# A change to a kernel

A Trainium2 kernel in raw Bass. Each change is traced through the code before it is run; then its result is given, and at the end why.

## The inputs

From the reference program:

~~~python
kernel_name = 'mk_decoder_preln_d2_seqx_r8_749c0c'
~~~

The reference program's inputs, by name, type and shape:

~~~text
x: float32 [4, 256, 256]
ctx_2048: float32 [4, 256, 256]
mask_BxS2_ik0: int32 [4, 256]
L0_attn_Wq: float32 [256, 32, 64]
L0_attn_bq: float32 [32, 64]
L0_attn_Wk: float32 [256, 8, 64]
L0_attn_bk: float32 [8, 64]
L0_attn_Wv: float32 [256, 8, 64]
L0_attn_bv: float32 [8, 64]
L0_attn_Wo: float32 [32, 64, 256]
L0_attn_bo: float32 [256]
L0_attn_sinks: float32 [32]
L0_xattn_Wq: float32 [256, 256]
L0_xattn_bq: float32 [256]
L0_xattn_Wk: float32 [256, 256]
L0_xattn_bk: float32 [256]
L0_xattn_Wv: float32 [256, 256]
L0_xattn_bv: float32 [256]
L0_xattn_Wo: float32 [256, 256]
L0_xattn_bo: float32 [256]
L0_xattn_ln_gamma: float32 [256]
L0_xattn_ln_beta: float32 [256]
L0_xattn_residual_scale: float32 []
L0_ffn_router_weight: float32 [8, 256]
L0_ffn_gate_up_proj: float32 [8, 352, 256]
L0_ffn_down_proj: float32 [8, 256, 176]
L0_ffn_sh_gate_w: float32 [704, 256]
L0_ffn_sh_up_w: float32 [704, 256]
L0_ffn_sh_down_w: float32 [256, 704]
L0_ffn_shared_gate_w: float32 [1, 256]
L1_attn_wq: float32 [2048, 256]
L1_attn_bq: float32 [2048]
L1_attn_wk: float32 [2048, 256]
L1_attn_bk: float32 [2048]
L1_attn_wv: float32 [2048, 256]
L1_attn_bv: float32 [2048]
L1_attn_wo: float32 [256, 2048]
L1_attn_bo: float32 [256]
L1_attn_ln_g: float32 [256]
L1_attn_ln_b: float32 [256]
L1_xattn_Wh: float32 [2, 128, 128]
L1_xattn_wg_w: float32 [256, 256]
L1_xattn_wo_w: float32 [256, 256]
L1_xattn_gn_gamma: float32 [256]
L1_xattn_gn_beta: float32 [256]
L1_ffn_W_q: float32 [256, 128]
L1_ffn_keys: float32 [2, 64, 64]
L1_ffn_down_embed: float32 [512, 256]
L1_ffn_up_embed: float32 [512, 256]
L1_ffn_gate_w: float32 [256, 1024]
L1_ffn_up_w: float32 [256, 1024]
L1_ffn_down_w: float32 [1024, 256]
~~~

## The kernel

This version passes the check below. Parts that the changes do not touch are left out, as marked.

~~~python
from contextlib import ExitStack
import numpy as np
import concourse.bass as bass
import concourse.mybir as mybir
from concourse.alu_op_type import AluOpType as ALU
F32 = mybir.dt.float32
F32R = mybir.dt.float32r
BF16 = mybir.dt.bfloat16
U32 = mybir.dt.uint32
ACT = mybir.ActivationFunctionType
AX = mybir.AxisListType
P = 128
B, S, D = 4, 256, 256
T = B * S
NT = T // P
KD = D // P
NC = 512
NH2 = T // NC
LN_EPS = 1e-5
A0_G, A0_R, A0_D, A0_WIN = 8, 4, 64, 128
A0_PAIRS = A0_R // 2
# ... lines 22 to 25 left out
A0_U = B * 2 * A0_PAIRS
# ... lines 27 to 47 left out
class Kernel:
# ... lines 49 to 52 left out
        self.xT = self.sb(ctx, "xT", [P, KD, T])
# ... lines 54 to 66 left out
    def fetch(self, eng, src, *groups):
        for group in groups:
            for name, shape, _ in AHEAD[group]:
                tile = self.tile[name]
                where = src[name] if name in src else src[name[:-1]][int(name[-1])]
                eng.dma_start(tile[tuple([slice(None)] * len(shape))], where).then_inc(self.arrived[group], 16)
    def wait(self, eng, group):
        eng.wait_ge(self.arrived[group], 16 * len(AHEAD[group]))
    def sb(self, ctx, name, shape, dt=F32):
        return ctx.enter_context(self.nc.sbuf_tensor("sb_" + name, shape, dt))
    def ps(self, ctx, name, n=NC):
        return ctx.enter_context(self.nc.psum_tensor(name, [P, n], F32))
    def sem(self, name):
        s = self.nc.alloc_semaphore(name=name)
        self.sems.append(s)
        return s
# ... lines 83 to 86 left out
def spread(column, *dims):
    p = column.shape[0]
    if len(dims) == 1:
        return column.to_broadcast([p, dims[0]])
    return column.rearrange("p (o n) -> p o n", o=1).to_broadcast([p, *dims])
def high_of(nc, out, x):
    return nc.scalar.copy(out, x)
def low_of(nc, out, x, high):
    return nc.vector.tensor_tensor(out, x, high, ALU.subtract)
def split_product(nc, out, a, b, start, stop, **kw):
    for i, (p, q) in enumerate(((1, 0), (0, 1), (0, 0))):
        ins = nc.tensor.matmul(out, a[p], b[q], start=start and i == 0, stop=stop and i == 2, **kw)
    return ins
HALF = NT // 2
# ... lines 101 to 109 left out
def row_scale(nc, dve, k, src, dst, rstd_ready, turn, half, out_sem):
    dve.wait_ge(rstd_ready, root_ready(turn, half))
    for t in range(half * HALF, (half + 1) * HALF):
        nc.vector.tensor_scalar(dst[:, t, :], src[:, t, :], k.mv[:, t, 0:1], k.rstd[:, t:t + 1],
                                ALU.subtract, ALU.mult).then_inc(out_sem, 1)
def row_scale_by(nc, dve, k, src, by, plus, mid, dst, done, rstd_ready, turn, half, mid_sem, count, out_sem):
    tiles = range(half * HALF, (half + 1) * HALF)
    dve.wait_ge(done, (turn * 2 + half + 1) * 2 * HALF)
    for t in tiles:
        nc.vector.scalar_tensor_tensor(out=mid[:, t, :], in0=src[:, t, :], scalar=k.mv[:, t, 0:1], in1=by(t),
                                       op0=ALU.subtract, op1=ALU.mult).then_inc(mid_sem, 1)
    dve.wait_ge(rstd_ready, root_ready(turn, half))
    for n, t in enumerate(tiles):
        dve.wait_ge(mid_sem, count + n + 1)
        nc.vector.scalar_tensor_tensor(out=dst[:, t, :], in0=mid[:, t, :], scalar=k.rstd[:, t:t + 1], in1=plus(t),
                                       op0=ALU.mult, op1=ALU.add).then_inc(out_sem, 1)
def norm_rows(nc, dve, k, src, dst, done, rstd_ready, turn, out_sem):
    for half in range(2):
        row_stats(nc, dve, k, src, done, turn, half)
    for half in range(2):
# ... lines 130 to 132 left out
def inverse_root(nc, pool, k, done, rstd_ready, turn, eps=LN_EPS, halves=range(2)):
    for half in halves:
        cols = slice(half * HALF, (half + 1) * HALF)
        pool.wait_ge(done, (turn * 2 + half + 1) * 2 * HALF)
        nc.gpsimd.tensor_scalar(k.ve[:, cols], k.mv[:, cols, 1], eps, None, ALU.add).then_inc(rstd_ready, 1)
        pool.wait_ge(rstd_ready, root_ready(turn, half) - 1)
        nc.gpsimd.tensor_tensor(k.rstd[:, cols], k.ve[:, cols], k.minus_half[:, cols], ALU.pow).then_inc(rstd_ready, 1)
def turn_rows(nc, pe, k, banks, xn_ready, base, turned):
    per = NC // P
    for h in range(NH2):
        for t in range(per):
            pe.wait_ge(xn_ready, base + h * per + t + 1)
            for d in range(KD):
                last = nc.tensor.transpose(banks[d * NH2 + h][:, t * P:(t + 1) * P],
                                           k.xn[:, h * per + t, d * P:(d + 1) * P], k.tile["ident"][:, :])
        last.then_inc(turned, 1)
def attention_0(nc, k, src):
    with ExitStack() as ctx:
# ... lines 151 to 173 stand in the diff
        den = sb("den", [P, 2, A0_R])
        O = [sb(f"O{i}", [P, A0_R, A0_D]) for i in range(2)]
        OT = [parts(f"OT{i}", [P, 2 * P]) for i in range(2)]
        pp = k.ps(ctx, "a0_pp")
        pS = [k.ps(ctx, f"a0_pS{i}") for i in range(2)]
        pT = k.ps(ctx, "a0_pT")
# ... lines 180 to 182 left out
        turn_banks = [pS[0], pS[1], pT, pOT]
        v_banks = [pS[0], pS[1], pO[0], pO[1]]
        sem = lambda name: k.sem("a0_" + name)
        wv_in, w_in, wo_in = sem("wv_in"), [sem("w_in0"), sem("w_in1")], [sem("wo_in0"), sem("wo_in1")]
        ln, xn_ready, turned, xT_ready = sem("ln"), sem("xn_ready"), sem("turned"), sem("xT_ready")
        proj, proj_used, roped, chunk = sem("proj"), sem("proj_used"), sem("roped"), sem("chunk")
        kr_done, valued, v_ready, ns_ready = sem("kr_done"), sem("valued"), sem("v_ready"), sem("ns_ready")
        scored, maxed, probs, turnedP, PT_ready = (sem("scored"), sem("maxed"), sem("probs"),
                                                   sem("turnedP"), sem("PT_ready"))
        pvd, shifted, es_ready, den_ready, O_ready = (sem("pvd"), sem("shifted"), sem("es_ready"),
                                                      sem("den_ready"), sem("O_ready"))
        turnedO, OT_ready, projected, added = sem("turnedO"), sem("OT_ready"), sem("projected"), sem("added")
# ... lines 195 to 203 stand in the diff
                for s in range(2):
                    step(i * 2 + (1 + s), (1 + s) % 2)
            last()
        def halves(G, par):
            if isinstance(G, int):
                return 16 * (G // 2 + 1)
            return G * 8 + (16 - 8 * par)
        def part_of(tile, j):
            return tile[:, j // NH2, (j % NH2) * NC:(j % NH2 + 1) * NC]
        block = ctx.enter_context(nc.Block())
        @block.sync
        def _(sp):
            xr = src["x"].rearrange("(t p) d -> p t d", p=P)
            for t in range(NT):
# ... lines 218 to 224 stand in the diff
            sp.dma_start(wo[1][:, :, :], src["a0_wo"][1]).then_inc(wo_in[1], 16)
            k.fetch(sp, src, "ctx", "x0", "m0")
# ... lines 227 to 233 stand in the diff
                    sp.dma_start(wo[s][:, :, :], src["a0_wo"][bass.ds(g, 1)].rearrange("g p c n -> p (g c) n"))\
                        .then_inc(wo_in[s], 16)
        @block.gpsimd
        def _(pool):
            nc.gpsimd.memset(v[:, :, :, A0_D:A0_D + 1], 1.0).then_inc(ones_set, 1)
            set_exponent(nc, k, rstd_ready)
# ... lines 240 to 261 stand in the diff
                nc.gpsimd.tensor_tensor(part[1][:, :], whole, part[0][:, :], ALU.subtract).then_inc(done, 1)
            def w_low(G, par):
# ... lines 264 to 280 stand in the diff
                act.wait_ge(w_in[par], halves(G, par))
                if not (isinstance(G, int) and G < 2):
                    act.wait_ge(proj, (G - 1) * NCH)
                high_of(nc, ws[par][0][:, :], w[par][:, 0:A0_NQ + A0_NK]).then_inc(w_high, 1)
            def wo_to_high(G, par):
                act.wait_ge(wo_in[par], halves(G, par))
                if not (isinstance(G, int) and G < 2):
                    act.wait_ge(projected, (G - 1) * NT)
# ... lines 289 to 295 stand in the diff
            def exps(G, par, u):
                U = G * A0_U + u
                act.wait_ge(maxed, U + 1)
                if not (isinstance(G, int) and G == 0 and u < 4):
                    act.wait_ge(turnedP, U - 3)
                for h in range(2):
                    out = nc.scalar.activation(Pm[u % 4][:, h, :], nS[u % 2][:, h, :], ACT.Exp,
# ... lines 303 to 305 left out
            def evac_PT(G, u):
                U = G * A0_U + u
                act.wait_ge(turnedP, U + 1)
                nc.scalar.copy(PT[u % 2][:, :, :, :].rearrange("p h c q -> p (h c q)"), pT[:, :])\
                    .then_inc(PT_ready, 1)
            def sink_exps(G, j):
                act.wait_ge(shifted, G * NT + j + 1)
                nc.scalar.activation(es[j % 4][:, :], ds[:, j % 2, :], ACT.Exp).then_inc(es_ready, 1)
# ... lines 314 to 319 stand in the diff
                wo_to_high(G, par)
                for u in range(A0_U):
                    if u >= 2 or not first:
                        evac_PT(G if u >= 2 else G - 1, (u - 2) % A0_U)
                    if u % 2 == 0 and (u >= 6 or not first):
                        evac_OT(G if u >= 6 else G - 1, (u // 2 - 3) % NT)
# ... lines 326 to 331 stand in the diff
                    evac_PT(A0_G - 1, u - 2)
                if u % 2 == 0:
                    evac_OT(A0_G - 1, u // 2 - 3)
        @block.vector
        def _(dve):
            dve.wait_ge(k.x_in, 16 * NT)
            norm_rows(nc, dve, k, k.x, k.xn, ln, rstd_ready, 0, xn_ready)
            for i, j in enumerate((0, 2, 1, 3)):
# ... lines 340 to 346 stand in the diff
                nc.vector.tensor_tensor(k.x[:, t, :], k.x[:, t, :], bo[:, :], ALU.add).then_inc(bo_in, 1)
            dve.wait_ge(bo_in, NT)
            def rope(G, par, c):
                n = c % 2
                bias = w[par][:, A0_W - A0_NB + c // 2:A0_W - A0_NB + c // 2 + 1]
                dve.wait_ge(w_in[par], halves(G, par))
                dve.wait_ge(proj, G * NCH + c + 1)
                if not (isinstance(G, int) and G == 0 and c < 2):
                    dve.wait_ge(chunk, G * NCH + (c - 1))
                a = pp[:, :].rearrange("p (b s) -> p b s", b=2)
                lo, hi = slice(0, 64), slice(64, 128)
                cs = lambda tab, rows: tab[rows, :].rearrange("p (o s) -> p o s", o=1).to_broadcast([rows.stop - rows.start, 2, S])
                nc.vector.scalar_tensor_tensor(out=t1[n][:, :, :], in0=a, scalar=bias,
                                               in1=cs(cosq, slice(0, 128)), op0=ALU.add, op1=ALU.mult)
                nc.vector.scalar_tensor_tensor(out=t2[n][lo, :, :], in0=a[hi], scalar=bias[hi],
                                               in1=cs(sinq, hi), op0=ALU.add, op1=ALU.mult)
                nc.vector.scalar_tensor_tensor(out=t2[n][hi, :, :], in0=a[lo], scalar=bias[lo],
                                               in1=cs(sinq, lo), op0=ALU.add, op1=ALU.mult).then_inc(roped, 1)
            def values(t):
                dve.wait_ge(valued, t + 1)
                nc.vector.tensor_tensor(v[:, :, t, 0:A0_D], v_banks[t % 4][:, :].rearrange("p (g n) -> p g n", g=A0_G),
                                        bv[:, :].rearrange("p (g n) -> p g n", g=A0_G), ALU.add).then_inc(v_ready, 1)
            def sinks(G, par):
                if not (isinstance(G, int) and G < 2):
                    dve.wait_ge(ns_ready, G)
                sink = A0_W - A0_R
                nc.vector.tensor_scalar(nsink[par][:, :], w[par][:, sink:sink + A0_R], -1.0, None,
                                        ALU.mult).then_inc(ns_ready, 1)
            def maxima(G, par, u):
                U, j = G * A0_U + u, u // 2
                k.wait(dve, "a0")
                dve.wait_ge(scored, U + 1)
                if u == 0:
                    dve.wait_ge(ns_ready, G + 1)
# ... lines 381 to 389 left out
            def shift(G, par, j):
                dve.wait_ge(maxed, G * A0_U + 2 * j + 2)
# ... lines 392 to 395 left out
            def outputs(G, j):
                dve.wait_ge(pvd, G * A0_U + 2 * j + 2)
                dve.wait_ge(es_ready, G * NT + j + 1)
                o = pO[j % 2][:, 0:A0_R * (A0_D + 1)].rearrange("p (h n) -> p h n", h=A0_R)
                nc.vector.tensor_tensor(den[:, 0, :], o[:, :, A0_D], es[j % 4][:, :], ALU.add).then_inc(den_ready, 1)
# ... lines 401 to 405 left out
                nc.vector.tensor_tensor(O[j % 2][:, :, :], o[:, :, 0:A0_D],
                                        den[:, 1, :].rearrange("p (h o) -> p h o", o=1).to_broadcast([P, A0_R, A0_D]),
                                        ALU.mult).then_inc(O_ready, 1)
            def add_y(G, j):
                dve.wait_ge(projected, G * NT + j + 1)
                if not (isinstance(G, int) and G == 0):
                    dve.wait_ge(added, G * NT + j)
                nc.vector.tensor_tensor(k.x[:, j, :], pY[:, 0:D], k.x[:, j, :], ALU.add).then_inc(added, 1)
            def low_OT(G, j):
                dve.wait_ge(OT_high, G * NT + j + 1)
                low_of(nc, OT[j % 2][1][:, :], pOT[:, 0:2 * P], OT[j % 2][0][:, :]).then_inc(OT_ready, 1)
            def body(G, par, first=False, last=False):
                for u in range(A0_U):
                    maxima(G, par, u)
                    if u % 2 == 1:
                        shift(G, par, u // 2)
                    if u % 2 == 0 and (u >= 4 or not first):
                        outputs(G if u >= 4 else G - 1, (u // 2 - 2) % NT)
                    if u % 2 == 0 and (u >= 6 or not first):
# ... lines 425 to 432 stand in the diff
            for t in range(NT):
                if t < NCH:
                    rope(0, 0, t)
                values(t)
            sinks(0, 0)
            groups(dve, lambda: body(0, 0, True), body, lambda: body(A0_G - 1, 1, last=True))
            for u in range(A0_U, A0_U + 8):
                if u % 2 == 0 and u // 2 - 2 < NT:
                    outputs(A0_G - 1, u // 2 - 2)
                if u % 2 == 0 and u // 2 - 3 < NT:
                    low_OT(A0_G - 1, u // 2 - 3)
                if u % 2 == 1 and (u - 1) // 2 - 3 < NT:
                    add_y(A0_G - 1, (u - 1) // 2 - 3)
            dve.wait_ge(added, A0_G * NT)
        @block.tensor
        def _(pe):
            k.wait(pe, "ident")
            turn_rows(nc, pe, k, turn_banks, xn_ready, 0, turned)
            def chunk_of(G, par, c):
                if c == 0:
                    pe.wait_ge(w_split, G + 1)
                if not (isinstance(G, int) and G == 0 and c == 0):
                    pe.wait_ge(roped, G * NCH + c)
                col = (c // 2) * P if c < 4 else 0
                half = c % 2
                for d in range(KD):
                    off = (d * A0_PAIRS * P + col) if c < 4 else (A0_NQ + d * P)
                    out = split_product(nc, pp[:, :], [g[:, off:off + P] for g in ws[par]],
                                        [x[:, d, half * NC:(half + 1) * NC] for x in k.xs],
                                        start=(d == 0), stop=(d == KD - 1))
                out.then_inc(proj, 1)
            def values_of(t):
                if t >= 4:
                    pe.wait_ge(v_ready, t - 3)
                for d in range(KD):
                    out = split_product(nc, v_banks[t % 4][:, :], [x[:, d, t * P:(t + 1) * P] for x in k.xs],
                                        [g[:, d * NC:(d + 1) * NC] for g in wvs],
                                        start=(d == 0), stop=(d == KD - 1))
                out.then_inc(valued, 1)
# ... lines 472 to 484 stand in the diff
                U = G * A0_U + u
                pe.wait_ge(probs, U + 1)
                if not (isinstance(G, int) and G == 0 and u < 1):
                    pe.wait_ge(PT_ready, U)
                for h in range(2):
                    for c in range(2):
                        out = nc.tensor.transpose(pT[:, (2 * h + c) * P:(2 * h + c + 1) * P],
                                                  Pm[u % 4][:, h, c * P:(c + 1) * P], k.tile["ident"][:, :])
                out.then_inc(turnedP, 1)
            def weigh(G, par, u):
                U, b, j, pair = G * A0_U + u, u // 4, u // 2, u % 2
                pe.wait_ge(PT_ready, U + 1)
                if pair == 0 and not (isinstance(G, int) and G == 0 and j < 2):
                    pe.wait_ge(O_ready, G * NT + j - 1)
                for h in range(2):
                    c0 = (2 * pair + h) * (A0_D + 1)
                    for c in range(2):
                        out = nc.tensor.matmul(pO[j % 2][:, c0:c0 + A0_D + 1], PT[u % 2][:, h, c, :],
                                               values_at(G, 2 * b + c), start=(c == 0), stop=(c == 1))
                out.then_inc(pvd, 1)
            def turn_O(G, j):
                pe.wait_ge(O_ready, G * NT + j + 1)
                if not (isinstance(G, int) and G == 0 and j < 1):
# ... lines 508 to 513 left out
            def project_out(G, par, j):
# ... lines 515 to 517 left out
                if not (isinstance(G, int) and G == 0 and j < 1):
                    pe.wait_ge(added, G * NT + j)
                for c in range(2):
                    out = split_product(nc, pY[:, 0:D], [g[:, c * P:(c + 1) * P] for g in OT[j % 2]],
                                        [g[:, c * D:(c + 1) * D] for g in wos[par]], start=(c == 0), stop=(c == 1))
                out.then_inc(projected, 1)
# ... lines 524 to 531 stand in the diff
                        weigh(G if u >= 3 else G - 1, par if u >= 3 else 1 - par, (u - 3) % A0_U)
                    if u % 2 == 0 and (u >= 6 or not first):
                        turn_O(G if u >= 6 else G - 1, (u // 2 - 3) % NT)
                    if u % 2 == 1 and (u >= 7 or not first):
                        project_out(G if u >= 7 else G - 1, par if u >= 7 else 1 - par, ((u - 1) // 2 - 3) % NT)
            pe.wait_ge(wv_split, 1)
            pe.wait_ge(xT_ready, 4)
            for t in range(NT):
                if t < NCH:
                    chunk_of(0, 0, t)
# ... lines 542 to 544 left out
            groups(pe, lambda: body(0, 0, True), body, lambda: body(A0_G - 1, 1, last=True))
            for u in range(A0_U, A0_U + 8):
                if u < A0_U + 2:
                    turn_P(A0_G - 1, u - 2)
                if u < A0_U + 3:
                    weigh(A0_G - 1, 1, u - 3)
                if u % 2 == 0 and u < A0_U + 6:
# ... lines 552 to 554 left out
def norm_and_turn(nc, k, ctx, tag, banks, eps=LN_EPS, split=False, whole=True):
    sem = lambda name: k.sem(f"{tag}_{name}")
# ... lines 557 to 568 left out
    def part(tile, j):
        return tile[:, j // NH2, (j % NH2) * NC:(j % NH2 + 1) * NC]
    BY_HALF = (0, 2, 1, 3)
    def on_scalar(act):
        for j in BY_HALF:
            act.wait_ge(turned, (j % NH2) + 1)
            if whole:
                nc.scalar.copy(part(k.xT, j), banks[j][:, :]).then_inc(xT_ready, 1)
            if split:
                high_of(nc, part(k.xs[0], j), banks[j][:, :]).then_inc(high_ready, 1)
# ... lines 579 to 590 left out
def cross_attention_0(nc, k, src):
    with ExitStack() as ctx:
        sb = lambda name, shape, dt=F32: k.sb(ctx, "x0_" + name, shape, dt)
        w = k.tile["x0_w"]
        cT = k.tile["ctxT"]
        cols = k.tile["x0_cols"]
# ... lines 597 to 600 left out
        parts = lambda name, shape: [sb(f"{name}_{part}", shape, F32R) for part in ("high", "low")]
        qT = [parts(f"qT{i}", [P, KD, S]) for i in range(2)]
# ... lines 603 to 612 left out
        pS = [k.ps(ctx, f"x0_pS{i}") for i in range(2)]
# ... lines 614 to 616 left out
        sem = lambda name: k.sem("x0_" + name)
# ... lines 618 to 624 left out
        scored, clip_done, probs, weighed = sem("scored"), sem("clip_done"), sem("probs"), sem("weighed")
# ... lines 626 to 632 left out
        def spread_heads(eng, b, m, done):
            for part in range(2):
                eng.tensor_tensor(qz[m][part][:, :, :],
                                  qT[b % 2][part][:, m:m + 1, :].to_broadcast([P, X0_HM, S]),
                                  hmask[:, :].rearrange("p (h o) -> p h o", o=1).to_broadcast([P, X0_HM, S]),
                                  ALU.mult).then_inc(done, 1)
        @block.gpsimd
        def _(pool):
# ... lines 641 to 643 left out
            for b in range(B):
                for m in range(KD):
                    if (b, m) != (0, 0):
                        if m == 0 or b == 0:
                            pool.wait_ge(q_out, b + 1)
                        if b >= 1:
                            pool.wait_ge(scored, X0_U * (b - 1) + X0_U // 2 * (m + 1))
# ... lines 651 to 653 left out
        def _(act):
            k.wait(act, "x0")
            for m in range(KD):
                for half in range(NH2):
                    act.wait_ge(keyed, 2 * m + half + 1)
                    nc.scalar.activation(kT[0][:, m, half * NC:(half + 1) * NC], front[2 * m + half][:, :], ACT.Identity,
                                         bias=cols[:, 2 + m:3 + m]).then_inc(k_high, 1)
            on_scalar(act)
            def queries_out(b):
# ... lines 663 to 667 left out
                for m in range(KD):
                    nc.scalar.activation(qT[b % 2][0][:, m, :], pp[:, m * S:(m + 1) * S], ACT.Identity,
                                         bias=cols[:, m:m + 1]).then_inc(q_high, 1)
# ... lines 671 to 693 left out
        def _(dve):
            on_vector(dve)
            k.wait(dve, "x0")
            for m in range(KD):
                for half in range(NH2):
                    dve.wait_ge(k_high, 2 * m + half + 1)
                    cols_ = slice(half * NC, (half + 1) * NC)
                    nc.vector.scalar_tensor_tensor(out=kT[1][:, m, cols_], in0=front[2 * m + half][:, :],
                                                   scalar=cols[:, 2 + m:3 + m], in1=kT[0][:, m, cols_],
                                                   op0=ALU.add, op1=ALU.subtract).then_inc(k_out, 1)
# ... lines 704 to 706 left out
            nc.vector.tensor_scalar(drop[:, :], keep[:, :], 1.0, X0_CLIP, ALU.subtract, ALU.mult).then_inc(consts, 1)
            dve.wait_ge(xn_ready, NT)
            for t in range(NT):
                nc.vector.tensor_tensor(k.x[:, t, :], k.x[:, t, :], rows[:, 3, :], ALU.add).then_inc(shaped, 1)
            def normalise(b, qt):
# ... lines 712 to 718 left out
                nc.vector.tensor_tensor(O[qt][:, :, :], o[:, :, 0:X0_D],
                                        rec[:, qt, :].rearrange("p (h o) -> p h o", o=1).to_broadcast([P, X0_H, X0_D]),
                                        ALU.mult).then_inc(O_ready, 1)
            def scale_delta(b, qt):
                j = 2 * b + qt
                dve.wait_ge(projected, j + 1)
                nc.vector.tensor_tensor(delta[:, j, :], pY[qt][:, 0:D], rows[:, 1, :],
                                        ALU.add).then_inc(scaled, 1)
# ... lines 727 to 745 left out
            def values_out(t):
                dve.wait_ge(valued, t // 2 + 1)
                nc.vector.tensor_tensor(v[:, t, :, 0:X0_D],
                                        back[t // 2][:, (t % 2) * D:(t % 2 + 1) * D].rearrange("p (h n) -> p h n", h=X0_H),
                                        bv, ALU.add).then_inc(v_out, 1)
# ... lines 751 to 757 left out
            for U in range(B * X0_U + 12):
# ... lines 759 to 763 left out
                if U < B * X0_U:
                    dve.wait_ge(scored, U + 1)
# ... lines 766 to 778 left out
        def _(pe):
# ... lines 780 to 805 left out
            def scores(U):
# ... lines 807 to 816 left out
                split_product(nc, pS[U % 2][:, :], [g[:, m, b * S + kt * P:b * S + (kt + 1) * P] for g in kT],
                              [g[:, h % X0_HM:h % X0_HM + 2, :].rearrange("p h s -> p (h s)") for g in qz[m]],
                              start=True, stop=True).then_inc(scored, 1)
            def weigh(n):
                b, pair = n // (X0_H // 2), n % (X0_H // 2)
# ... lines 822 to 878 left out
def experts_0(nc, k, src):
    with ExitStack() as ctx:
        sb = lambda name, shape, dt=F32: k.sb(ctx, "m0_" + name, shape, dt)
# ... lines 882 to 884 left out
        at = sb("at", [P, NT, 8], U32)
# ... lines 886 to 896 left out
        parts = lambda name, shape: [sb(f"{name}_{part}", shape, F32R) for part in ("high", "low")]
# ... lines 898 to 907 left out
        sem = lambda name: k.sem("m0_" + name)
# ... lines 909 to 933 left out
        def arrivals(n, par, ahead=1):
# ... lines 935 to 967 left out
        def _(act):
            def gate_up_high(n, par):
# ... lines 970 to 974 left out
                high_of(nc, gus[par][0][:, :], gu[par][:, :]).then_inc(gu_high, 1)
            def down_high(n, par):
# ... lines 977 to 981 left out
                high_of(nc, dns[par][0][:, :], dn[par][:, :]).then_inc(dn_high, 1)
# ... lines 983 to 986 left out
            for h in range(2):
                act.wait_ge(turnedC, 1)
                nc.scalar.copy(combT[:, h * NC:(h + 1) * NC], acc[1 + h][0:M0_COLS, :]).then_inc(combT_ready, 1)
            def step(n, par):
# ... lines 991 to 998 left out
                for h in range(2):
                    act.wait_ge(h_ready, 2 * n + h + 1)
                    high_of(nc, hs[par][0][:, h * NC:(h + 1) * NC], hT[h][:, :]).then_inc(h_high, 1)
            tiles(act, step)
        @block.vector
        def _(dve):
            def gate_up_low(n, par):
                dve.wait_ge(gu_high, n + 1)
                low_of(nc, gus[par][1][:, :], gu[par][:, :], gus[par][0][:, :]).then_inc(gu_split, 1)
            def down_low(n, par):
                dve.wait_ge(dn_high, n + 1)
                low_of(nc, dns[par][1][:, :], dn[par][:, :], dns[par][0][:, :]).then_inc(dn_split, 1)
            def h_low(n, par):
                for h in range(2):
                    dve.wait_ge(h_high, 2 * n + h + 1)
                    half = slice(h * NC, (h + 1) * NC)
                    low_of(nc, hs[par][1][:, half], hT[h][:, :], hs[par][0][:, half]).then_inc(h_split, 1)
# ... lines 1016 to 1025 left out
            for t in range(NT):
                dve.wait_ge(routed, t + 1)
                nc.vector.max_index(at[:, t, :], top[:, t, :], lg[:, t, 0:M0_E]).then_inc(lg_ready, 1)
            dve.wait_ge(lg_ready, 1 + NT)
            nc.vector.tensor_tensor(gap[:, :, 0:1], top[:, :, 1:2], top[:, :, 0:1], ALU.subtract)
            nc.vector.tensor_scalar(gap[:, :, 1:2], lg[:, :, M0_E:M0_E + 1], -1.0, None, ALU.mult).then_inc(gates, 1)
            nc.vector.tensor_copy(atf[:, :, :], at[:, :, 0:2]).then_inc(comb_ready, 1)
# ... lines 1033 to 1038 left out
            nc.vector.tensor_scalar(eg[:, :, :], eg[:, :, :], 1.0, None, ALU.add).then_inc(comb_ready, 1)
# ... lines 1040 to 1042 left out
            nc.vector.tensor_scalar(eg[:, :, 0:1], eg[:, :, 0:1], 1.0, None, ALU.subtract).then_inc(comb_ready, 1)
            dve.wait_ge(comb_ready, 6)
            nc.vector.tensor_tensor(share[:, :, 2:3], eg[:, :, 0:1], share[:, :, 0:1], ALU.mult).then_inc(comb_ready, 1)
# ... lines 1046 to 1053 left out
            nc.vector.tensor_tensor(comb[:, :, 0:M0_E], hot[:, :, 0, :], hot[:, :, 1, :], ALU.add).then_inc(comb_ready, 1)
            def times_up(n, par):
                for h in range(2):
# ... lines 1057 to 1059 left out
                    nc.vector.tensor_tensor(hu[h][:, :], sg[h][:, :], pu[h][:, :], ALU.mult).then_inc(up_done, 1)
            def times_combine(n, par):
                dve.wait_ge(cw_in[par], arrivals(n, par, 0))
                for h in range(2):
# ... lines 1064 to 1066 left out
                    nc.vector.tensor_tensor(hT[h][:, :], hu[h][:, :], cw[par][:, h * NC:(h + 1) * NC],
                                            ALU.mult).then_inc(h_ready, 1)
# ... lines 1069 to 1077 left out
            for a in range(4):
                nc.vector.tensor_tensor(k.x[:, 2 * a:2 * a + 2, :], acc[a][:, :].rearrange("p (t n) -> p t n", t=2),
                                        k.x[:, 2 * a:2 * a + 2, :], ALU.add).then_inc(added, 1)
# ... lines 1081 to 1140 left out
def attention_1(nc, k, src):
    with ExitStack() as ctx:
        sb = lambda name, shape, dt=F32: k.sb(ctx, "a1_" + name, shape, dt)
        w = [k.tile[f"a1_w{i}"] for i in range(2)]
        wv = k.tile["a1_wv0"]
        wo = [k.tile[f"a1_wo{i}"] for i in range(2)]
        parts = lambda name, shape: [sb(f"{name}_{part}", shape, F32R) for part in ("high", "low")]
        ws = [parts(f"w{i}", [P, 2 * KD * P]) for i in range(2)]
        wvs = parts("wv", [P, KD * 2 * P])
# ... lines 1150 to 1153 left out
        qT = [sb(f"qT{i}", [P, T]) for i in range(2)]
        kT = [sb(f"kT{i}", [P, T]) for i in range(2)]
        v = sb("v", [P, 2, NT, P + 1])
        t1 = [sb(f"t1{i}", [P, 2, S]) for i in range(2)]
        t2 = [sb(f"t2{i}", [P, 2, S]) for i in range(2)]
# ... lines 1159 to 1161 left out
        Pm = [sb(f"Pm{i}", [P, 3 * P]) for i in range(2)]
# ... lines 1163 to 1167 left out
        pS = [k.ps(ctx, f"a1_pS{i}") for i in range(2)]
# ... lines 1169 to 1173 left out
        sem = lambda name: k.sem("a1_" + name)
        ones_set, gate = sem("ones_set"), sem("gate")
        w_in, wo_in, wv_in = [sem("w_in0"), sem("w_in1")], [sem("wo_in0"), sem("wo_in1")], sem("wv_in")
        w_high, w_split, wo_high, wo_split, wv_high, wv_split = (sem("w_high"), sem("w_split"), sem("wo_high"),
                                                                 sem("wo_split"), sem("wv_high"), sem("wv_split"))
# ... lines 1179 to 1182 left out
        proj, roped, chunk, v_ready = sem("proj"), sem("roped"), sem("chunk"), sem("v_ready")
        scored, maxed, probs, turnedP, PT_ready = (sem("scored"), sem("maxed"), sem("probs"),
# ... lines 1185 to 1200 left out
        def exists(H, b, lag, first, drain):
            return not ((first and b < lag) or (drain and b >= lag))
# ... lines 1203 to 1211 left out
        def chunks(par, b, last, drain):
            return () if last or drain else CHUNKS[par][b]
# ... lines 1214 to 1217 left out
        def _(sp):
            with sp.Fori(0, (A1_H - 2) // 2) as i:
                sp.wait_ge(wv_split, i * 2 + 2)
                sp.dma_start(wv[:, :], src["a1_wv"][bass.ds(i + 1, 1)].rearrange("g p n -> p (g n)")).then_inc(wv_in, 16)
                for s in range(2):
                    h = i * 2 + (2 + s)
                    sp.wait_ge(chunk, (h - 1) * 4)
                    sp.dma_start(w[s][:, :], src["a1_w"][bass.ds(h, 1)].rearrange("g p n -> p (g n)"))\
                        .then_inc(w_in[s], 16)
# ... lines 1227 to 1230 left out
        def _(pool):
# ... lines 1232 to 1235 left out
            def low(counter, n, whole, part, done, by=1):
                pool.wait_ge(counter, n)
                nc.gpsimd.tensor_tensor(part[1][:, :], whole, part[0][:, :], ALU.subtract).then_inc(done, by)
            def w_low(X, par):
                low(w_high, X + 1, w[par][:, 0:2 * KD * P], ws[par], w_split)
            def project(X, par):
                for c in range(4):
                    pool.wait_ge(roped, X * 4 + (c + 1))
                    dst, half = (qT, kT)[c // 2][par], c % 2
                    nc.gpsimd.tensor_tensor(dst[:, half * NC:(half + 1) * NC],
                                            t1[c % 2][:, :, :].rearrange("p b s -> p (b s)"),
                                            t2[c % 2][:, :, :].rearrange("p b s -> p (b s)"),
                                            ALU.add).then_inc(chunk, 1)
            def step(H, par, first=False, last=False, drain=False):
# ... lines 1250 to 1263 left out
        def _(act):
            def w_to_high(X, par):
# ... lines 1266 to 1270 left out
                high_of(nc, ws[par][0][:, :], w[par][:, 0:2 * KD * P]).then_inc(w_high, 1)
            def wo_to_high(H, par):
# ... lines 1273 to 1275 left out
                high_of(nc, wos[par][0][:, :], wo[par][:, 0:D]).then_inc(wo_high, 1)
            w_to_high(0, 0)
            high_of(nc, wvs[0][:, :], wv[:, :]).then_inc(wv_high, 2)
            for j in (0, 2, 1, 3):
                act.wait_ge(turned, (j % NH2) + 1)
                high_of(nc, part_of(k.xs[0], j), turn_banks[j][:, :]).then_inc(x_high, 1)
# ... lines 1282 to 1288 left out
            def swap(X, par, c):
                n, kind = c % 2, c // 2
                act.wait_ge(proj, filled(X, c))
                if not before(X, c, 2):
                    act.wait_ge(chunk, X * 4 + (c - 1))
# ... lines 1294 to 1299 left out
            def step(H, par, first=False, last=False, drain=False):
                if not drain:
                    if not last:
                        w_to_high(H + 1, 1 - par)
                        if par == 1:
                            act.wait_ge(wv_in, H * 8 + 8)
                            act.wait_ge(proj, H * 6 + 6)
                            high_of(nc, wvs[0][:, :], wv[:, :]).then_inc(wv_high, 2)
                    wo_to_high(H, par)
                for b in range(A1_U if not drain else 2):
                    cc = chunks(par, b, last, drain)
                    if exists(H, b, 1, first, drain):
# ... lines 1312 to 1323 left out
                    if exists(H, b, 2, first, drain):
                        h, u, _ = after(H, b, 2)
                        act.wait_ge(turnedO, h * A1_U + (u + 1))
                        high_of(nc, OT[u % 2][0][:, :], pOT[:, 0:2 * P]).then_inc(OT_high, 1)
# ... lines 1328 to 1336 left out
        def _(dve):
# ... lines 1338 to 1347 left out
            for i, j in enumerate((0, 2, 1, 3)):
                dve.wait_ge(x_high, i + 1)
                low_of(nc, part_of(k.xs[1], j), turn_banks[j][:, :], part_of(k.xs[0], j)).then_inc(xT_ready, 1)
            def base_tile(t):
                nc.vector.tensor_tensor(k.x[:, t, :], k.x[:, t, :], rows[:, 2, :], ALU.add).then_inc(based, 1)
                dve.wait_ge(based, NT + 2 * t + 1)
                nc.vector.tensor_tensor(k.x[:, t, :], k.x[:, t, :], hn[:, t, :], ALU.add).then_inc(based, 1)
            def rope(X, par, c):
                n, kind = c % 2, c // 2
                bias = w[par][:, A1_W - 2 + kind:A1_W - 1 + kind]
                dve.wait_ge(swapped, X * 4 + (c + 1))
                table = lambda i: cs[:, 2 * kind + i:2 * kind + i + 1, :].to_broadcast([P, 2, S])
                nc.vector.scalar_tensor_tensor(out=t1[n][:, :, :], in0=pp[n][:, :].rearrange("p (b s) -> p b s", b=2),
                                               scalar=bias, in1=table(0), op0=ALU.add, op1=ALU.mult)
                nc.vector.tensor_tensor(t2[n][:, :, :], t2[n][:, :, :], table(1), ALU.mult).then_inc(roped, 1)
            def maxima(H, b):
                dve.wait_ge(scored, H * A1_U + (b + 1))
# ... lines 1365 to 1422 left out
        def _(pe):
            k.wait(pe, "a1")
            turn_rows(nc, pe, k, turn_banks, xn_ready, 0, turned)
            def chunk_of(X, par, c):
                if c < 2:
                    if not before(X, c, 2):
                        pe.wait_ge(v_ready, X * 2 + (c - 1))
                else:
                    pe.wait_ge(roped, X * 4 + (c - 1 if c < 6 else c - 3))
                if c == 0:
                    pe.wait_ge(w_split, X + 1)
                if c == 4:
                    pe.wait_ge(wv_split, X + 2)
                if c < 4:
                    for d in range(KD):
                        off = ((c // 2) * KD + d) * P
                        out = split_product(nc, pp[c % 2][:, :], [g[:, off:off + P] for g in ws[par]],
                                            [x[:, d, (c % 2) * NC:(c % 2 + 1) * NC] for x in k.xs],
                                            start=(d == 0), stop=(d == KD - 1))
                else:
                    for t in range(2):
                        for d in range(KD):
                            tt = 2 * (c - 4) + t
                            out = split_product(nc, pp[c % 2][:, t * 2 * P:(t + 1) * 2 * P],
                                                [x[:, d, tt * P:(tt + 1) * P] for x in k.xs],
                                                [g[:, d * 2 * P:(d + 1) * 2 * P] for g in wvs],
                                                start=(d == 0), stop=(d == KD - 1))
                out.then_inc(proj, 1)
# ... lines 1451 to 1523 left out
def retention_1(nc, k, src):
    with ExitStack() as ctx:
        sb = lambda name, shape, dt=F32: k.sb(ctx, "x1_" + name, shape, dt)
# ... lines 1527 to 1539 left out
        sem = lambda name: k.sem("x1_" + name)
# ... lines 1541 to 1543 left out
        scored, raw_ready, A_ready, weighed, O_ready = (sem("scored"), sem("raw_ready"), sem("A_ready"),
# ... lines 1545 to 1679 left out
def memory_1(nc, k, src):
    with ExitStack() as ctx:
        sb = lambda name, shape, dt=F32: k.sb(ctx, "f1_" + name, shape, dt)
        wq, keys, iota = k.tile["f1_wq"], k.tile["f1_keys"], k.tile["f1_iota"]
        QI = sb("QI", [F1_R, T, 2])
        R = sb("R", [P, 2, NT, F1_KEYS])
        top = sb("top", [P, 2, NT, F1_TOP])
        at = sb("at", [P, 2, NT, F1_TOP], U32)
# ... lines 1688 to 1708 left out
        parts = lambda name, shape: [sb(f"{name}_{part}", shape, F32R) for part in ("high", "low")]
# ... lines 1710 to 1716 left out
        sem = lambda name: k.sem("f1_" + name)
# ... lines 1718 to 1720 left out
        w_in = [sem(f"w_in{i}") for i in range(3)]
# ... lines 1722 to 1776 left out
        def _(act):
# ... lines 1778 to 1806 left out
            spread = 0
# ... lines 1808 to 2040 left out
def program(nc, src, out, start=0, stages=6):
# ... lines 2042 to 2059 left out
def layouts(a):
# ... lines 2061 to 2063 left out
    half = A0_D // 2
# ... lines 2065 to 2073 left out
    slot = (np.arange(P) // 32) % 2
# ... lines 2075 to 2081 left out
    G = A0_G
# ... lines 2083 to 2109 left out
    half = P // 2
# ... lines 2111 to 2124 left out
    wv = a["L1_attn_wv"].reshape(A1_H // 2, 2 * P, KD, P)
# ... lines 2126 to 2152 left out
    src = {n: nc.dram_tensor(n, v.shape, mybir.dt.from_np(v.dtype), kind="ExternalInput").ap()
           for n, v in arrays.items()}
# ... lines 2155 to 2158 left out
~~~

## The check

Each version is built for the chip and then run in the instruction-level simulator with its race detector on. The run must end, and the outputs must be finite and agree with the reference within bounds. A version can fail by a data race, a semaphore race, a deadlock, NaN or inf, wrong values, a read of memory that it has not written, or a refusal by the build. The simulator fills memory that was never written with NaN and refuses most reads of bytes that still belong to an earlier tile.

## Change 1, to the kernel above

~~~diff
--- before.py
+++ after.py
@@ -151,23 +151,23 @@
         sb = lambda name, shape, dt=F32: k.sb(ctx, "a0_" + name, shape, dt)
         w = [sb(f"w{i}", [P, A0_W]) for i in range(2)]
         wo = [sb(f"wo{i}", [P, KD, D]) for i in range(2)]
-        wv = sb("wv", [P, KD * A0_G * A0_D])
         parts = lambda name, shape: [sb(f"{name}_{part}", shape, F32R) for part in ("high", "low")]
+        wv = k.xT[:, 0, :]
         ws = [parts(f"w{i}", [P, A0_NQ + A0_NK]) for i in range(2)]
         wos = [parts(f"wo{i}", [P, KD * D]) for i in range(2)]
         wvs = parts("wv", [P, KD * A0_G * A0_D])
         bv = sb("bv", [P, A0_G * A0_D])
         cosq, sinq, wmask, slotm, bo = (k.tile["a0_" + n] for n in ("cos", "sin", "mask", "slot", "bo"))
-        qT = [[sb(f"qT{i}{j}", [P, T]) for j in range(A0_PAIRS)] for i in range(2)]
-        kz = [sb(f"kz{i}", [P, B, 2, S]) for i in range(2)]
-        kr = sb("kr", [P, 2, S])
+        qT = [[parts(f"qT{i}{j}", [P, T]) for j in range(A0_PAIRS)] for i in range(2)]
+        kz = parts("kz", [P, B, 2, S])
+        kr = parts("kr", [P, 2, S])
         v = sb("v", [P, A0_G, NT, A0_D + 1])
         t1 = [sb(f"t1{i}", [P, 2, S]) for i in range(2)]
         t2 = [sb(f"t2{i}", [P, 2, S]) for i in range(2)]
         nsink = [sb(f"nsink{i}", [P, A0_R]) for i in range(2)]
         nS = [sb(f"nS{i}", [P, 2, S]) for i in range(2)]
         nm = [sb(f"nm{i}", [P, A0_R]) for i in range(4)]
-        Pm = [sb(f"Pm{i}", [P, 2, S]) for i in range(4)]
+        Pm = [k.xT[:, i // 2, (i % 2) * NC:(i % 2 + 1) * NC].rearrange("p (h s) -> p h s", h=2) for i in range(4)]
         PT = [sb(f"PT{i}", [P, 2, 2, P]) for i in range(2)]
         ds = sb("ds", [P, 2, A0_R])
         es = [sb(f"es{i}", [P, A0_R]) for i in range(4)]
@@ -195,9 +195,13 @@
         x_high, w_high, w_split, wo_high, wo_split, wv_high, wv_split, OT_high = (
             sem("x_high"), sem("w_high"), sem("w_split"), sem("wo_high"), sem("wo_split"), sem("wv_high"),
             sem("wv_split"), sem("OT_high"))
+        rotated, rot_high, kr_low = sem("rotated"), sem("rot_high"), sem("kr_low")
         bo_in, ones_set, rstd_ready, gate = sem("bo_in"), sem("ones_set"), sem("rstd_ready"), sem("gate")
         NCH = 6
-        CH_AT = {2 * c + 2: c for c in range(NCH)}
+        def chunk_at(G, par, u, first=False, last=False):
+            if u == 0:
+                return None if first else (G, par, NCH - 1)
+            return (G + 1, 1 - par, u // 2 - 1) if u % 2 == 0 and u < 2 * NCH and not last else None
         def groups(eng, first, step, last):
             first()
             with eng.Fori(0, (A0_G - 2) // 2) as i:
@@ -218,7 +222,7 @@
                 sp.dma_start(k.x[:, t, :], xr[:, t, :]).then_inc(k.x_in, 16)
             k.fetch(sp, src, "ident", "a0")
             sp.dma_start(w[0][:, :], src["a0_w"][0]).then_inc(w_in[0], 16)
-            sp.dma_start(wv[:, :], src["a0_wv"]).then_inc(wv_in, 16)
+            sp.dma_start(wv, src["a0_wv"]).then_inc(wv_in, 16)
             sp.dma_start(bv[:, :], src["a0_bv"]).then_inc(wv_in, 16)
             sp.dma_start(wo[0][:, :, :], src["a0_wo"][0]).then_inc(wo_in[0], 16)
             sp.dma_start(w[1][:, :], src["a0_w"][1]).then_inc(w_in[1], 16)
@@ -227,7 +231,7 @@
             with sp.Fori(0, (A0_G - 2) // 2) as i:
                 for s in range(2):
                     g = i * 2 + (2 + s)
-                    sp.wait_ge(ns_ready, g - 1)
+                    sp.wait_ge(roped, (g - 1) * NCH)
                     sp.dma_start(w[s][:, :], src["a0_w"][bass.ds(g, 1)].rearrange("g p n -> p (g n)"))\
                         .then_inc(w_in[s], 16)
                     sp.wait_ge(added, (g - 1) * NT)
@@ -240,22 +244,25 @@
             inverse_root(nc, pool, k, ln, rstd_ready, 0)
             def project(G, par, c):
                 pool.wait_ge(roped, G * 6 + c + 1)
+                nc.gpsimd.tensor_tensor(t1[c % 2][:, :, :], t1[c % 2][:, :, :], t2[c % 2][:, :, :], ALU.add)\
+                    .then_inc(rotated, 1)
+                pool.wait_ge(rot_high, G * 6 + c + 1)
+                half = c % 2
                 if c < 4:
-                    half = c % 2
-                    nc.gpsimd.tensor_tensor(qT[par][c // 2][:, half * NC:(half + 1) * NC],
-                                            t1[c % 2][:, :, :].rearrange("p b s -> p (b s)"),
-                                            t2[c % 2][:, :, :].rearrange("p b s -> p (b s)"),
-                                            ALU.add).then_inc(chunk, 1)
+                    cols = slice(half * NC, (half + 1) * NC)
+                    high, low = (part[:, cols].rearrange("p (b s) -> p b s", b=2) for part in qT[par][c // 2])
+                    nc.gpsimd.tensor_tensor(low, t1[c % 2][:, :, :], high, ALU.subtract).then_inc(chunk, 1)
                 else:
-                    half = c - 4
-                    pool.wait_ge(chunk, G * NCH + c)
-                    nc.gpsimd.tensor_tensor(kr[:, :, :], t1[c % 2][:, :, :], t2[c % 2][:, :, :],
-                                            ALU.add).then_inc(kr_done, 1)
+                    nc.gpsimd.tensor_tensor(kr[1][:, :, :], t1[c % 2][:, :, :], kr[0][:, :, :], ALU.subtract)\
+                        .then_inc(kr_low, 1)
                     k.wait(pool, "a0")
-                    pool.wait_ge(kr_done, G * 2 + half + 1)
-                    for slot in range(2):
-                        out = nc.gpsimd.tensor_tensor(kz[par][:, 2 * half:2 * half + 2, slot, :], kr[:, :, :],
-                                                      spread(slotm[:, slot:slot + 1], 2, S), ALU.mult)
+                    pool.wait_ge(kr_low, G * 2 + half + 1)
+                    if not (isinstance(G, int) and G == 0):
+                        pool.wait_ge(scored, (G - 1) * A0_U + A0_U // 2 * (half + 1))
+                    for part in range(2):
+                        for slot in range(2):
+                            out = nc.gpsimd.tensor_tensor(kz[part][:, 2 * half:2 * half + 2, slot, :], kr[part][:, :, :],
+                                                          spread(slotm[:, slot:slot + 1], 2, S), ALU.mult)
                     out.then_inc(chunk, 1)
             def low(counter, n, whole, part, done):
                 pool.wait_ge(counter, n)
@@ -264,17 +271,19 @@
                 low(w_high, G + 1, w[par][:, 0:A0_NQ + A0_NK], ws[par], w_split)
             def wo_low(G, par):
                 low(wo_high, G + 1, wo[par][:, :, :].rearrange("p c n -> p (c n)"), wos[par], wo_split)
-            def body(G, par, last=False):
+            def body(G, par, first=False, last=False):
                 if not last:
                     w_low(G + 1, 1 - par)
+                if not first:
+                    project(G, par, NCH - 1)
                 wo_low(G, par)
                 if not last:
-                    for c in range(NCH):
+                    for c in range(NCH - 1):
                         project(G + 1, 1 - par, c)
             w_low(0, 0)
             for c in range(NCH):
                 project(0, 0, c)
-            groups(pool, lambda: body(0, 0), body, lambda: body(A0_G - 1, 1, last=True))
+            groups(pool, lambda: body(0, 0, first=True), body, lambda: body(A0_G - 1, 1, last=True))
         @block.scalar
         def _(act):
             def w_to_high(G, par):
@@ -289,7 +298,7 @@
                 high_of(nc, wos[par][0][:, :], wo[par][:, :, :].rearrange("p c n -> p (c n)")).then_inc(wo_high, 1)
             w_to_high(0, 0)
             act.wait_ge(wv_in, 32)
-            high_of(nc, wvs[0][:, :], wv[:, :]).then_inc(wv_high, 1)
+            high_of(nc, wvs[0][:, :], wv).then_inc(wv_high, 1)
             for j in (0, 2, 1, 3):
                 act.wait_ge(turned, (j % NH2) + 1)
                 high_of(nc, part_of(k.xs[0], j), turn_banks[j][:, :]).then_inc(x_high, 1)
@@ -314,6 +323,15 @@
             def evac_OT(G, j):
                 act.wait_ge(turnedO, G * NT + j + 1)
                 high_of(nc, OT[j % 2][0][:, :], pOT[:, 0:2 * P]).then_inc(OT_high, 1)
+            def rotated_to_high(G, par, c):
+                act.wait_ge(rotated, G * NCH + c + 1)
+                if c < 4:
+                    out = qT[par][c // 2][0][:, (c % 2) * NC:(c % 2 + 1) * NC].rearrange("p (b s) -> p b s", b=2)
+                else:
+                    if not (isinstance(G, int) and G == 0 and c == 4):
+                        act.wait_ge(chunk, G * NCH + (c if c == 5 else 0))
+                    out = kr[0][:, :, :]
+                high_of(nc, out, t1[c % 2][:, :, :]).then_inc(rot_high, 1)
             def body(G, par, first=False, last=False):
                 if not last:
                     w_to_high(G + 1, 1 - par)
@@ -326,6 +344,11 @@
                     exps(G, par, u)
                     if u % 2 == 1:
                         sink_exps(G, u // 2)
+                    at = chunk_at(G, par, u - 1, first, last) if u % 2 == 1 else None
+                    if at:
+                        rotated_to_high(*at)
+            for c in range(NCH):
+                rotated_to_high(0, 0, c)
             groups(act, lambda: body(0, 0, True), body, lambda: body(A0_G - 1, 1, last=True))
             for u in range(A0_U, A0_U + 6):
                 if u < A0_U + 2:
@@ -340,7 +363,7 @@
                 dve.wait_ge(x_high, i + 1)
                 low_of(nc, part_of(k.xs[1], j), turn_banks[j][:, :], part_of(k.xs[0], j)).then_inc(xT_ready, 1)
             dve.wait_ge(wv_high, 1)
-            low_of(nc, wvs[1][:, :], wv[:, :], wvs[0][:, :]).then_inc(wv_split, 1)
+            low_of(nc, wvs[1][:, :], wv, wvs[0][:, :]).then_inc(wv_split, 1)
             k.wait(dve, "a0")
             dve.wait_ge(xn_ready, NT)
             for t in range(NT):
@@ -425,8 +448,9 @@
                         low_OT(G if u >= 6 else G - 1, (u // 2 - 3) % NT)
                     if u % 2 == 1 and (u >= 7 or not first):
                         add_y(G if u >= 7 else G - 1, ((u - 1) // 2 - 3) % NT)
-                    if u in CH_AT and not last:
-                        rope(G + 1, 1 - par, CH_AT[u])
+                    at = chunk_at(G, par, u, first, last)
+                    if at:
+                        rope(*at)
                     if u == 14 and not last:
                         sinks(G + 1, 1 - par)
             dve.wait_ge(wv_in, 32)
@@ -472,13 +496,15 @@
             def scores(G, par, u):
                 U, b, qt, pair = G * A0_U + u, u // 4, (u // 2) % 2, u % 2
                 if u == 0:
-                    pe.wait_ge(chunk, (G + 1) * NCH)
+                    pe.wait_ge(chunk, G * NCH + (NCH - 1))
+                if u == A0_U // 2:
+                    pe.wait_ge(chunk, G * NCH + NCH)
                 if not (isinstance(G, int) and G == 0 and u < 2):
                     pe.wait_ge(maxed, U - 1)
                 c = b * S + qt * P
-                nc.tensor.matmul(pS[u % 2][:, :], qT[par][pair][:, c:c + P],
-                                 kz[par][:, b, :, :].rearrange("p h s -> p (h s)"),
-                                 start=True, stop=True).then_inc(scored, 1)
+                split_product(nc, pS[u % 2][:, :], [g[:, c:c + P] for g in qT[par][pair]],
+                              [g[:, b, :, :].rearrange("p h s -> p (h s)") for g in kz],
+                              start=True, stop=True).then_inc(scored, 1)
             def values_at(G, t):
                 return v[:, G, t, :] if isinstance(G, int) else v[:, bass.ds(G, 1), t, :].rearrange("p g n -> p (g n)")
             def turn_P(G, u):
@@ -524,8 +550,9 @@
             def body(G, par, first=False, last=False):
                 for u in range(A0_U):
                     scores(G, par, u)
-                    if u in CH_AT and not last:
-                        chunk_of(G + 1, 1 - par, CH_AT[u])
+                    at = chunk_at(G, par, u, first, last)
+                    if at:
+                        chunk_of(*at)
                     if u >= 2 or not first:
                         turn_P(G if u >= 2 else G - 1, (u - 2) % A0_U)
                     if u >= 3 or not first:
~~~

### Trace

1. Hunks in order.
   - `wv` becomes `k.xT[:, 0, :]`. `qT` gains high/low F32R parts. `kz` changes from two F32 copies to one high/low pair. `kr` is split. `Pm[0..3]` become views of `k.xT`.
   - New semaphores are `rotated`, `rot_high` and `kr_low`. `CH_AT` becomes `chunk_at`.
   - The sync queue loads `wv`, and its reload of `w[s]` now waits on `roped` instead of `ns_ready`.
   - Pool `project` rotates `t1` in place, waits for the scalar rounding, then subtracts. Pool `body` moves chunk 5 into the next group.
   - Scalar gains `rotated_to_high`.
   - The vector and tensor bodies use `chunk_at`. `scores` becomes a `split_product`, with a second chunk wait at u = 8.

2. Sizes. `wv` holds 2·8·64 = 1024 fp32 per partition, exactly one `xT[:, d, :]` row of T = 1024. Each `Pm` view is 512 elements, reshaped to 2 x 256. Added: `qT` 16 KiB and `kr` 2 KiB. Removed: 4 KiB and 8 KiB. `kz` stays at 16 KiB. Growth is about 6 KiB; the total cannot be formed from the printed lines.

3. Does `Pm` overwrite `wv` too early? The first `exps` waits `maxed` 1. That needs `scored`, and the tensor queue waits `wv_split` 1 before any chunk. `wv_split` follows both the scalar and the vector read of `wv`. The aliasing is ordered by `pe.wait_ge(wv_split, 1)`.

4. Operands. Pool multiplies and subtracts SBUF tensors only, with no PSUM operand. The score matmuls take F32R on both sides, 128 x 128 against 512 columns, which is one bank. `start` is set only on the first of the three matmuls, so the accumulation is regular.

5. `chunk_at` by hand, with A0_U = 16. Body 0: u = 2, 4, 6, 8, 10 give chunks 0..4 of group 1. u = 12 gives nothing, because 12 < 12 is false. Body 1, u = 0 gives chunk 5 of group 1. Body 7 gives only its own chunk 5. Group 0 does all six in its prologue. Pool's `body` matches: `project(G, par, 5)` unless first, then chunks 0..4 of G + 1 unless last. Scalar emits the same at u + 1.

6. Is single `kz` overwritten while read? Chunk 4 of group 1 writes b = 0, 1 after `scored` >= 0·16 + 8, so scores u = 0..7 of group 0 are done. Chunk 5 waits for 16. Readers wait for chunk 6G + 5 at u = 0 and 6G + 6 at u = 8, where b = 2 starts. Both directions are covered.

7. `kr` and `t1`. Scalar writes `kr[0]` for chunk 4 of group G after `chunk` >= 6G, and for chunk 5 after 6G + 5, so the earlier `kz` products are finished. Pool writes `kr[1]` only after `rot_high`. `rope` for chunk c waits `chunk` >= 6G + c − 1, which comes after both the scalar read and the pool subtraction of that `t1`. In-place rotation is ordered by `rotated`, then `rot_high`.

8. `qT` reuse. Group G + 1 writes the buffer that group G − 1 scored from. The scalar writes begin at u = 3 of body G, after `exps` has waited on body G's `maxed`, so the scores of G − 1 are done.

9. Could the shifted chunk 5 deadlock? In body G, pool first does `w_low(G + 1)`, which needs scalar's `w_to_high` at the body's start. That needs `proj` >= 6G and the reload behind `roped` >= 6G, both from group G − 1. Then tensor u = 0 issues chunk 5, vector u = 0 ropes it, scalar u = 1 rounds it, and pool finishes it before scores u = 8. Nothing waits on a later step of the same queue.

10. The changed sync wait: `sp.wait_ge(roped, (g - 1) * NCH)`, followed by a load over all of `w[s]`. The removed wait was `ns_ready >= g - 1`. `sinks` reads `w[par][:, sink:sink + A0_R]` on the vector queue and increments `ns_ready`. Does `roped` still cover that read?
    - Middle, g = 3: `roped` 12 is reached by `rope(1, 1, 5)` at u = 0 of body 1. `sinks(1, 1)` ran at u = 14 of body 0, earlier in the vector's strict FIFO. Covered.
    - Last, g = 7: `roped` 36 comes from `rope(5, 1, 5)` in body 5, and `sinks(5, 1)` ran in body 4. Covered.
    - First, g = 2: the wait is `roped` 6. The vector prologue is `for t in range(NT)`: `if t < NCH: rope(0, 0, t)`, then `values(t)`, and only after the loop `sinks(0, 0)`. `roped` reaches 6 at t = 5. Still ahead lie `values(5)`, `values(6)`, `values(7)` and then the sink read of `w[0]`.

11. Does another line hold back the g = 2 load? In front of it on the sync queue are only loads and `k.fetch`; the first wait in the loop is this one. The wait on `added` comes after the load. `values(6)` and `values(7)` still depend on later tensor products, so the window is several instructions long. The Trainium skill's DMA page says the issuing sequencer performs the semaphore wait and the DMA engines do not wait, so once 6 is seen the load runs beside the vector queue.

12. Bytes: the load covers `w[0][:, :]`, including the last `A0_R` columns that `sinks(0, 0)` negates into `nsink[0]`. It is a DRAM-to-SBUF write against a vector read with no edge between them. Other readers of `w[0]`, the high/low split and the rope biases, all precede `roped` 6; only the sink read is uncovered.

13. Forecast. The moved wait is right for steady groups, where chunk 5 comes after the sinks, but wrong for group 0, whose sinks follow its chunk 5. The unordered pair exists on every schedule, so the race detector should report it on `w[0]`. If the load lands first, group 0 would also use group 2's sinks, but the race is met first. No other fault was found.

Verdict before the run: it fails with a data race (chance of passing: 6 in 100).

### Result

The version failed with a data race.

~~~text
RaceCondition: Single-core race (core 0)
READ(sb_a0_w0) without proper synchronization with prior op WRITE(sb_a0_w0) that updates a0_w_in0 to 32, but this READ only waited on a0_w_in0 >= 16. The prior op is SDMA packets on HWDGE queue of SP (qSPDynamicHW) engines 0,1,2,3,4,5,6,7,8,9,10,11,12,13,14,15 (#33 on engine 0).
Prior Instruction I-103 :  SP DMACopy out=[dt.float32@sb_a0_w0_set:[[775, 128], [1, 775]], R64[SP_bcreg0_lo:SP_bcreg0_hi]] in=[dt.float32@a0_w_set:R[SP_tmp_101][[775, 128], [1, 775]], R64[SP_bcreg0_lo:SP_bcreg0_hi]] queue=qSPDynamicHW mode=Copy oob_is_err=True cce_op=AluOpType.bypass single_packet=False ant_dge_precooked=True  update:S[a0_w_in0]+=16
Current Instruction I-1267 : DVE TensorScalarPtr out=[dt.float32@sb_a0_nsink0_set:[[4, 128], [1, 4]]] in=[dt.float32@sb_a0_w0_set+771:[[775, 128], [1, 4]], -1] op0=AluOpType.mult reverse0=False op1=AluOpType.bypass reverse1=False apply_transpose=False is_tensor_scalar_addr=False is_scalar_tensor_tensor=False is_tensor_tensor_scan=False negate_second_output=False  update:S[a0_ns_ready]++1
~~~

## Trying a fix

Step 10 found it: I-103 is the g = 2 load raising `a0_w_in0` to 32; I-1267 is `sinks(0, 0)` reading `sb_a0_w0` from column 771, covered only by 16. The load needs `ns_ready` again, beside `roped`, which still protects chunk 5's bias.

~~~diff
--- before.py
+++ after.py
@@ -232,4 +232,5 @@
                 for s in range(2):
                     g = i * 2 + (2 + s)
+                    sp.wait_ge(ns_ready, g - 1)
                     sp.wait_ge(roped, (g - 1) * NCH)
                     sp.dma_start(w[s][:, :], src["a0_w"][bass.ds(g, 1)].rearrange("g p n -> p (g n)"))\
~~~

For g = 2 the load now waits `ns_ready` 1, raised by `sinks(0, 0)`; later loads wait for sinks that already precede their `roped` count. No cycle appears: that sink needs only group 0's first load. The wait stood in the passing version, so its count is sound. The remaining risk is a fault in the aliased `xT` or the shifted chunk 5 that the early stop hid. Chance of passing: 89 in 100.

The patched version passed the check.

The run confirms the cure: the reported pair is gone and the whole check passes, though the patched version was not run on a chip. At g = 2 the load gives up overlap with the last prologue `values` calls; from g = 3 the added wait orders nothing new. "that sink needs only group 0's first load" is false: `sinks(0, 0)` also stands behind the prologue's ropes and `values` in the vector queue, but none of these needs the g = 2 load.

## Why change 1 failed

The deciding rule comes from the code and the message: a reload may overwrite bytes only when it is ordered after every read of their old contents, here by a semaphore. Before the change, `sp.wait_ge(ns_ready, g - 1)` put every reload after the sink read, the first included.

A chip would be exposed too: the Trainium skill's overview calls unsynchronised access to the same memory a real hazard. Early arrival gives group 0 the sinks of group 2 (not run).

The trace in hindsight. Step 10 decided it: it ran the moved wait for g = 2, 3 and 7 and found only g = 2 uncovered. Steps 11 and 12 hold: nothing else delays the load, and the sink columns are the overlap.

Step 2 left the total open because lines are omitted; the patched version, which keeps the same buffers, settles that it fits. Its pass also bears out, for the checker, what steps 3 and 6 to 9 say of `wv`, `kz`, `kr`, `t1`, `qT` and the shifted chunk.

To carry over. When a reload's wait is moved to another semaphore, list every reader of the buffer and check that each precedes the new count in the prologue as well as in the steady loop.
